# A change to a kernel

A Trainium2 kernel in Tile. Each change is traced through the code before it is run; then its result is given, and at the end why.

## The inputs

The reference program's inputs, by name, type and shape:

~~~text
x: float32 [512, 768]
src: int32 [8704]
dst: int32 [8704]
edge_type_3: int32 [8704]
edge_type_4: int32 [8704]
L0_gnn_W1: float32 [768, 6144]
L0_gnn_a_src1: float32 [8, 768]
L0_gnn_a_dst1: float32 [8, 768]
L0_gnn_b1: float32 [6144]
L0_gnn_W2: float32 [6144, 768]
L0_gnn_a_src2: float32 [1, 768]
L0_gnn_a_dst2: float32 [1, 768]
L0_gnn_b2: float32 [768]
L1_gnn_W1: float32 [3, 768, 768]
L1_gnn_q1: float32 [768, 4]
L1_gnn_k1: float32 [768, 4]
L1_gnn_b1: float32 [768]
L1_gnn_W2: float32 [3, 768, 768]
L1_gnn_q2: float32 [768, 1]
L1_gnn_k2: float32 [768, 1]
L1_gnn_b2: float32 [768]
L2_gnn_W1: float32 [4, 768, 768]
L2_gnn_root1: float32 [768, 768]
L2_gnn_b1: float32 [768]
L2_gnn_W2: float32 [4, 768, 768]
L2_gnn_root2: float32 [768, 768]
L2_gnn_b2: float32 [768]
L2_gnn_W3: float32 [4, 768, 768]
L2_gnn_root3: float32 [768, 768]
L2_gnn_b3: float32 [768]
L3_gnn_W1: float32 [768, 768]
L3_gnn_b1: float32 [768]
L3_gnn_W2: float32 [768, 768]
L3_gnn_b2: float32 [768]
~~~

## The kernel

This version passes the check below. Parts that the changes do not touch are left out, as marked.

~~~python
from contextlib import ExitStack
import concourse.bass as bass
import concourse.tile as tile
from concourse import mybir
from concourse.masks import make_identity
from concourse._compat import with_exitstack
# ... lines 7 to 12 stand in the diff
PSUM = bass.MemoryType.PSUM
P = 128
NEG = -1.0e30
BIG = 3.0e38
SOFT_EPS = 1e-16
LN_EPS = 1e-5
SLOPE = 0.2
@with_exitstack
def gnn_stack_kernel(ctx: ExitStack, tc: tile.TileContext, a: dict, out: bass.AP):
    nc = tc.nc
    N, D = a["x"].shape
    (E,) = a["src"].shape
    NB = N // P
    KC = D // P
    HD = D // 2
    NCH = E // P
# ... lines 29 to 34 stand in the diff
    node = ctx.enter_context(tc.tile_pool(name="node", bufs=1))
    tmp = ctx.enter_context(tc.tile_pool(name="tmp", bufs=2))
    psum = ctx.enter_context(tc.tile_pool(name="psum", bufs=8, space=PSUM))
    def bank(name):
        return psum.tile([P, 512], F32, tag="bank", name=name)
    turn = [0]
    def evacuate(dst, src):
        turn[0] += 1
        if turn[0] % 2:
            nc.scalar.copy(dst, src)
        else:
            nc.vector.tensor_copy(dst, src)
    def load_weight(w, name):
        rows = w.rearrange("(c p) f -> p c f", p=P)
        blocks = []
        for j in range(2):
            t = wpool.tile([P, KC // 2, D], F32, tag="w", name=f"{name}_{j}")
            nc.sync.dma_start(t, rows[:, j * (KC // 2) : (j + 1) * (KC // 2), :])
            blocks += [t[:, c, :] for c in range(KC // 2)]
        return blocks
    def row_on_all(pool, v, name, tag, bufs=None):
        t = pool.tile([P, D], F32, tag=tag, name=name, bufs=bufs)
        nc.gpsimd.dma_start(t, bass.AP(tensor=v.tensor, offset=v.offset, ap=[[0, P], [1, D]]))
        return t
    x = node.tile([P, NB, D], F32, tag="x", name="x")
    edges = {}
    with tc.tile_pool(name="setup", bufs=1) as setup:
        for name in ("src", "dst", "edge_type_3", "edge_type_4"):
            e = setup.tile([P, NCH], I32, tag=name, name=f"{name}_i")
            nc.scalar.dma_start(e, a[name].rearrange("(p c) -> p c", p=P))
            edges[name] = const.tile([P, NCH], F32, tag=name, name=f"{name}_f")
            nc.vector.tensor_copy(edges[name], e)
        nc.sync.dma_start(x, a["x"].rearrange("(b p) d -> p b d", p=P))
        nkeys = max(R3, R4) * N
        keys_i = setup.tile([P, nkeys], I32, tag="keys", name="keys_i")
        nc.gpsimd.iota(keys_i, pattern=[[1, nkeys]], base=0, channel_multiplier=0)
        keys = const.tile([P, nkeys], F16, tag="keys16", name="keys")
        nc.vector.tensor_copy(keys, keys_i)
        ident = const.tile([P, P], F32, tag="ident", name="ident")
# ... lines 74 to 79 stand in the diff
        first, at = {}, 0
        for name in columns:
            k = a[name].shape[0] // P
            nc.gpsimd.dma_start(brow[at : at + k, :], a[name].rearrange("(c p) -> c p", p=P))
            first[name] = at
            at += k
        pb = bank("pb")
        nc.tensor.transpose(pb[:, :nrows], brow, ident[:nrows, :nrows])
        bcols = const.tile([P, nrows], F32, tag="bcols", name="bcols")
# ... lines 89 to 97 stand in the diff
        for c in range(NCH):
            hot_d = pool.tile([P, N], F16, tag="hot_d", name=f"hot_d_{key}_{r}_{c}")
            nc.vector.tensor_scalar(
                hot_d, keys[:, :N], edges["dst"][:, c : c + 1], None, op0=ALU.is_equal
            )
            hot_s = pool.tile([P, N], F16, tag="hot_s", name=f"hot_s_{key}_{r}_{c}")
            nc.vector.tensor_scalar(
                hot_s, keys[:, r * N : (r + 1) * N], edges[key][:, c : c + 1], None,
                op0=ALU.is_equal,
            )
            for b in range(NB):
                nc.tensor.matmul(
                    banks[b], hot_d[:, b * P : (b + 1) * P], hot_s,
                    start=(c == 0), stop=(c == NCH - 1),
                )
        return banks
    def transpose_nodes(dst, rows, b, name):
        for j in range(2):
            pt = bank(f"{name}_t{b}_{j}")
            for i in range(KC // 2):
                c = j * (KC // 2) + i
                nc.tensor.transpose(
                    pt[:, i * P : (i + 1) * P], rows[:, c * P : (c + 1) * P], ident
                )
            evacuate(
                dst[:, j * (KC // 2) : (j + 1) * (KC // 2), b * P : (b + 1) * P],
                pt[:, :HD].rearrange("p (c n) -> p c n", n=P),
            )
    def project(xT, w, b, name):
        halves = []
        for j in range(2):
            ph = bank(f"{name}_{b}_{j}")
            for k in range(KC):
                nc.tensor.matmul(
                    ph[:, :HD], xT[:, k, b * P : (b + 1) * P], w[k][:, j * HD : (j + 1) * HD],
                    start=(k == 0), stop=(k == KC - 1),
                )
            halves.append(ph)
        return halves
    def elu(dst, ps, bias, name):
        ex = tmp.tile([P, N], F32, tag="elu_e", name=f"{name}_e")
        nc.vector.tensor_scalar(ex, ps, bias, 0.0, op0=ALU.add, op1=ALU.min)
        nc.scalar.activation(ex, ex, AF.Exp)
        up = tmp.tile([P, N], F32, tag="elu_r", name=f"{name}_r")
        nc.scalar.activation(up, ps, AF.Relu, bias=bias)
        nc.vector.scalar_tensor_tensor(dst, ex, -1.0, up, op0=ALU.add, op1=ALU.add)
    def softmax_weights(z, mask, cnt, name):
# ... lines 145 to 150 left out
        nc.scalar.activation(z, z, AF.Exp, bias=nmax, scale=-1.0)
# ... lines 152 to 158 left out
    def transpose_weights(dst, z, b, nk, name):
        for g in range(nk // NB):
            pt = bank(f"{name}_{b}_{g}")
            for i in range(NB):
                k = g * NB + i
                nc.tensor.transpose(pt[:, i * P : (i + 1) * P], z[:, k * P : (k + 1) * P], ident)
            evacuate(
                dst[:, g * NB : (g + 1) * NB, b * P : (b + 1) * P],
                pt.rearrange("p (k n) -> p k n", n=P),
            )
# ... lines 169 to 172 left out
    def add_and_norm(halves, b, name):
        y = tmp.tile([P, D], F32, tag="y", name=f"{name}_y{b}")
        stats = small.tile([P, 2, 6], F32, tag="stats", name=f"{name}_stats{b}")
        for j in range(2):
            half = y[:, j * HD : (j + 1) * HD]
            nc.vector.tensor_tensor(
                half, halves[j][:, :HD], x[:, b, j * HD : (j + 1) * HD], op=ALU.add
            )
            nc.vector.bn_stats(stats[:, j, :], half)
        mv = small.tile([P, 2], F32, tag="mv", name=f"{name}_mv{b}")
        nc.vector.bn_aggr(mv, stats)
        rstd = small.tile([P, 1], F32, tag="rstd", name=f"{name}_rstd{b}")
        nc.scalar.activation(rstd, mv[:, 1:2], AF.Sqrt, bias=eps)
        nc.vector.reciprocal(rstd, rstd)
        nc.vector.tensor_scalar(
            x[:, b, :], y, mv[:, 0:1], rstd, op0=ALU.subtract, op1=ALU.mult
        )
    def row_layer_end(lhs, rhs, nk, bias, name, extra=None, nextT=None):
        residual_with_bias(bias)
        for b in range(NB):
            halves = []
            for j in range(2):
                po = bank(f"{name}_o{b}_{j}")
                sl = slice(j * HD, (j + 1) * HD)
                for k in range(nk):
                    nc.tensor.matmul(
                        po[:, :HD], lhs(k, b), rhs(k)[:, sl], start=(k == 0), stop=(k == nk - 1)
                    )
                halves.append(po)
# ... lines 202 to 534 stand in the diff
    "L0_gnn_W2", "L0_gnn_a_src2", "L0_gnn_a_dst2", "L0_gnn_b2",
    "L1_gnn_W1", "L1_gnn_q1", "L1_gnn_k1", "L1_gnn_b1",
    "L1_gnn_W2", "L1_gnn_q2", "L1_gnn_k2", "L1_gnn_b2",
    "L2_gnn_W1", "L2_gnn_root1", "L2_gnn_b1",
    "L2_gnn_W2", "L2_gnn_root2", "L2_gnn_b2",
    "L2_gnn_W3", "L2_gnn_root3", "L2_gnn_b3",
    "L3_gnn_W1", "L3_gnn_b1", "L3_gnn_W2", "L3_gnn_b2",
]
_OUTS = [((512, 768), "float32")]
def kernel(**inputs):
# ... lines 545 to 557 left out
    outs = [
        nc.dram_tensor(f"out_{i}_dram", shape, _mybir.dt.from_np(_np.dtype(dtype)), kind="ExternalOutput").ap()
        for i, (shape, dtype) in enumerate(_OUTS)
# ... lines 561 to 566 left out
~~~

## The check

Each version is built for the chip and then run in the instruction-level simulator with its race detector on. The run must end, and the outputs must be finite and agree with the reference within bounds. A version can fail by a data race, a semaphore race, a deadlock, NaN or inf, wrong values, a read of memory that it has not written, or a refusal by the build. The simulator fills memory that was never written with NaN and refuses most reads of bytes that still belong to an earlier tile. Tile gives a tile its slot at its first write; tiles of one tag take their slots in the order in which the code first writes them, while other ready work may be reordered; a deadlock over slots is found when the kernel is built.

## Change 1, to the kernel above

~~~diff
--- before.py
+++ after.py
@@ -7,6 +7,8 @@
 F32 = mybir.dt.float32
 F16 = mybir.dt.float16
 I32 = mybir.dt.int32
+DIGIT = 3
+MANY = 16384.0
 AF = mybir.ActivationFunctionType
 ALU = mybir.AluOpType
 AX = mybir.AxisListType
@@ -29,6 +31,7 @@
     R3, R4 = a["L1_gnn_W1"].shape[0], a["L2_gnn_W1"].shape[0]
     H0, H1 = a["L0_gnn_a_src1"].shape[0], a["L1_gnn_q1"].shape[1]
     assert N == 512 and D == 768 and E % P == 0 and H1 == 4
+    assert R3 == 3 and R4 == 4 and E < MANY
     const = ctx.enter_context(tc.tile_pool(name="const", bufs=1))
     small = ctx.enter_context(tc.tile_pool(name="small", bufs=4))
     wpool = ctx.enter_context(tc.tile_pool(name="weights", bufs=4))
@@ -74,6 +77,8 @@
         make_identity(nc, ident)
         eps = const.tile([P, 1], F32, tag="eps", name="eps")
         nc.vector.memset(eps, LN_EPS)
+        ones = const.tile([P, 1], F32, tag="ones", name="ones")
+        nc.vector.memset(ones, 1.0)
         columns = ("L0_gnn_b1", "L1_gnn_b1", "L2_gnn_b1", "L2_gnn_b2", "L3_gnn_b1")
         nrows = sum(a[n].shape[0] // P for n in columns)
         brow = setup.tile([nrows, P], F32, tag="brow", name="brow")
@@ -89,9 +94,12 @@
         nc.vector.tensor_copy(bcols, pb[:, :nrows])
     def bias_column(name, c):
         return bcols[:, first[name] + c : first[name] + c + 1]
+    types = {}
     for t in ("edge_type_3", "edge_type_4"):
+        types[t] = edges[t]
+        edges[t] = const.tile([P, NCH], F32, tag=f"{t}_key", name=f"{t}_key")
         nc.vector.scalar_tensor_tensor(
-            edges[t], edges[t], float(N), edges["src"], op0=ALU.mult, op1=ALU.add
+            edges[t], types[t], float(N), edges["src"], op0=ALU.mult, op1=ALU.add
         )
     def count_edges(pool, key, r):
         banks = [bank(f"cnt_{key}_{r}_{b}") for b in range(NB)]
@@ -202,333 +210,435 @@
             add_and_norm(halves, b, name)
             if nextT is not None:
                 transpose_nodes(nextT, x[:, b, :], b, f"{name}_x")
-    c3_stack = ExitStack()
-    c3_pool = c3_stack.enter_context(tc.tile_pool(name="counts3", bufs=1, side="right"))
-    c3 = c3_pool.tile([P, NB, R3, N], F32, tag="c3", name="c3")
     xT = node.tile([P, KC, N], F32, tag="xT", name="xT_0")
     for b in range(NB):
         transpose_nodes(xT, x[:, b, :], b, "x0")
-    with tc.tile_pool(name="hot3", bufs=4) as hot:
+    dram = ctx.enter_context(tc.tile_pool(name="dram", bufs=1, space=bass.MemoryType.DRAM))
+    packed_store = dram.tile([P, NB, N], I32, tag="packed", name="packed_store")
+    flag = const.tile([1, 1], I32, tag="flag", name="flag")
+    def digit(dst, packed, k):
+        nc.vector.tensor_scalar(
+            dst, packed, DIGIT * k, (1 << DIGIT) - 1,
+            op0=ALU.logical_shift_right, op1=ALU.bitwise_and,
+        )
+    with tc.tile_pool(name="pack", bufs=1) as pack, tc.tile_pool(name="hotp", bufs=4) as hot:
+        pairs = {1: (9, 1), 2: (65, 1), 3: (513, 1), 4: (241, 17), 5: (331, 99)}
+        t3, t4 = types["edge_type_3"], types["edge_type_4"]
+        jj = pack.tile([P, NCH], F32, tag="jj", name="jj")
+        low = pack.tile([P, NCH], F32, tag="low", name="low")
+        term = pack.tile([P, NCH], F32, tag="term", name="term")
+        fac = [pack.tile([P, NCH], F32, tag=f"fac{i}", name=f"fac{i}") for i in range(2)]
+        nc.vector.scalar_tensor_tensor(jj, t4, 3.0, t3, op0=ALU.add, op1=ALU.subtract)
+        nc.vector.tensor_scalar(term, t4, float(R4 - 1), None, op0=ALU.is_lt)
+        nc.vector.tensor_tensor(jj, jj, term, op=ALU.mult)
+        nc.vector.tensor_scalar(term, t3, 2.0, 56.0, op0=ALU.is_equal, op1=ALU.mult)
+        nc.vector.tensor_scalar(low, t3, 1.0, 7.0, op0=ALU.is_ge, op1=ALU.mult)
+        nc.vector.scalar_tensor_tensor(low, term, 1.0, low, op0=ALU.add, op1=ALU.add)
+        for i in range(2):
+            nc.vector.memset(fac[i], 1.0)
+            for j, f in pairs.items():
+                if f[i] == 1:
+                    continue
+                nc.vector.tensor_scalar(
+                    term, jj, float(j), float(f[i] - 1), op0=ALU.is_equal, op1=ALU.mult
+                )
+                nc.vector.tensor_add(fac[i], fac[i], term)
+        nc.vector.tensor_mul(fac[0], fac[0], low)
+        banks = [bank(f"pk_{b}") for b in range(NB)]
+        for c in range(NCH):
+            cc = slice(c, c + 1)
+            hot_d = hot.tile([P, N], F16, tag="hot_d", name=f"hot_d_{c}")
+            nc.vector.tensor_scalar(
+                hot_d, keys[:, :N], edges["dst"][:, cc], fac[0][:, cc],
+                op0=ALU.is_equal, op1=ALU.mult,
+            )
+            hot_s = hot.tile([P, N], F16, tag="hot_s", name=f"hot_s_{c}")
+            nc.vector.tensor_scalar(
+                hot_s, keys[:, :N], edges["src"][:, cc], fac[1][:, cc],
+                op0=ALU.is_equal, op1=ALU.mult,
+            )
+            for b in range(NB):
+                nc.tensor.matmul(
+                    banks[b], hot_d[:, b * P : (b + 1) * P], hot_s,
+                    start=(c == 0), stop=(c == NCH - 1),
+                )
+        packed = pack.tile([P, NB, N], I32, tag="packed", name="packed")
+        for b in range(NB):
+            evacuate(packed[:, b, :], banks[b])
+        nc.sync.dma_start(packed_store, packed)
+        d = [pack.tile([P, NB, N], I32, tag=f"d{r}", name=f"d{r}") for r in range(R3)]
         for r in range(R3):
-            for b, ps in enumerate(count_edges(hot, "edge_type_3", r)):
-                nc.scalar.copy(c3[:, b, r, :], ps)
-    def all_types(dst):
-        for b in range(NB):
-            nc.vector.tensor_add(dst[:, b, :], c3[:, b, 0, :], c3[:, b, 1, :])
-            for r in range(2, R3):
-                nc.vector.tensor_add(dst[:, b, :], dst[:, b, :], c3[:, b, r, :])
-    with (
-        tc.tile_pool(name="l0", bufs=1) as l0,
-        tc.tile_pool(name="l0_h", bufs=7) as hpool,
-        tc.tile_pool(name="l0_w", bufs=2) as work,
-    ):
-        ctot = l0.tile([P, NB, N], F32, tag="ctot", name="ctot")
-        mask = l0.tile([P, NB, N], F32, tag="mask", name="mask")
-        all_types(ctot)
-        nc.vector.tensor_scalar(mask, ctot, 0.0, NEG, op0=ALU.is_equal, op1=ALU.mult)
-        h2 = [l0.tile([P, D], F32, tag=f"h2_{b}", name=f"h2_{b}") for b in range(NB)]
-        def attention_rows(src_row, dst_row, name):
-            return [
-                row_on_all(work, v, f"{name}_{s}", "arow", bufs=3)
-                for s, v in (("s", src_row), ("d", dst_row))
-            ]
-        def score_columns(dst, rows, h, b, name):
-            for i, row in enumerate(rows):
-                junk = tmp.tile([P, D], F32, tag="y", name=f"{name}_j{b}_{i}")
-                nc.vector.tensor_tensor_reduce(
-                    out=junk, in0=h, in1=row, scale=1.0, scalar=0.0,
-                    op0=ALU.mult, op1=ALU.add, accum_out=dst[:, i, b : b + 1],
-                )
-        def weights(cols, name):
-            pk = bank(f"{name}_k")
-            for b in range(NB):
-                nc.tensor.transpose(
-                    pk[:, b * P : (b + 1) * P], cols[:, 0, b : b + 1].to_broadcast([P, P]), ident
-                )
-            zs = []
-            for b in range(NB):
-                z = work.tile([P, N], F32, tag="z", name=f"{name}_z{b}", bufs=5)
-                nc.scalar.activation(z, pk, AF.Identity, bias=cols[:, 1, b : b + 1])
-                softmax_weights(z, mask[:, b, :], ctot[:, b, :], f"{name}_{b}")
-                zs.append(z)
-            return zs
-        def transposed(zs, name):
-            wT = work.tile([P, NB, N], F32, tag="wT", name=f"{name}_wT")
-            for b in range(NB):
-                transpose_weights(wT, zs[b], b, NB, f"{name}_wt")
-            return wT
-        class Head:
-            def __init__(self, i):
-                self.i, self.name = i, f"g{i}"
-                self.rows = attention_rows(
-                    a["L0_gnn_a_src1"][i], a["L0_gnn_a_dst1"][i], self.name
-                )
-                self.w = load_weight(a["L0_gnn_W1"][:, i * D : (i + 1) * D], f"{self.name}_w1")
-                self.cols = small.tile([P, 2, NB], F32, tag="cols", name=f"{self.name}_cols")
-                self.h = []
-            def project(self, b):
-                h = hpool.tile([P, D], F32, tag="h", name=f"{self.name}_h{b}")
-                for j, ph in enumerate(project(xT, self.w, b, f"{self.name}_p")):
-                    evacuate(h[:, j * HD : (j + 1) * HD], ph[:, :HD])
-                self.h.append(h)
-                score_columns(self.cols, self.rows, h, b, self.name)
-            def score(self):
-                self.z = weights(self.cols, self.name)
-            def aggregate(self):
-                wT = transposed(self.z, self.name)
-                self.y = []
-                for c in range(KC):
-                    po = bank(f"{self.name}_o{c}")
-                    for k in range(NB):
-                        nc.tensor.matmul(
-                            po, self.h[k][:, c * P : (c + 1) * P], wT[:, k, :],
-                            start=(k == 0), stop=(k == NB - 1),
-                        )
-                    y = work.tile([P, N], F32, tag="y1", name=f"{self.name}_y{c}", bufs=7)
-                    elu(y, po, bias_column("L0_gnn_b1", self.i * KC + c), f"{self.name}_elu{c}")
-                    self.y.append(y)
-            def second(self):
-                w = load_weight(a["L0_gnn_W2"][self.i * D : (self.i + 1) * D, :], f"{self.name}_w2")
-                for b in range(NB):
-                    for j in range(2):
-                        sl = slice(j * HD, (j + 1) * HD)
-                        ph = bank(f"{self.name}_s{b}_{j}")
-                        for k in range(KC):
-                            nc.tensor.matmul(
-                                ph[:, :HD], self.y[k][:, b * P : (b + 1) * P], w[k][:, sl],
-                                start=(k == 0), stop=(k == KC - 1),
-                            )
-                        if self.i == 0:
-                            evacuate(h2[b][:, sl], ph[:, :HD])
-                        else:
-                            nc.vector.tensor_add(h2[b][:, sl], h2[b][:, sl], ph[:, :HD])
-        head = Head(0)
-        for b in range(NB):
-            head.project(b)
-        for i in range(H0):
-            after = Head(i + 1) if i + 1 < H0 else None
-            if after:
-                after.project(0)
-            head.score()
-            if after:
-                after.project(1)
-                after.project(2)
-            head.aggregate()
-            if after:
-                after.project(3)
-            head.second()
-            head = after
-        rows2 = attention_rows(a["L0_gnn_a_src2"][0], a["L0_gnn_a_dst2"][0], "g_last")
-        cols2 = small.tile([P, 2, NB], F32, tag="cols", name="g_last_cols")
-        for b in range(NB):
-            score_columns(cols2, rows2, h2[b], b, "g_last")
-        wT2 = transposed(weights(cols2, "g_last"), "g_last")
-        xT = node.tile([P, KC, N], F32, tag="xT", name="xT_1")
-        row_layer_end(
-            lambda k, b: wT2[:, k, b * P : (b + 1) * P], lambda k: h2[k], NB,
-            a["L0_gnn_b2"], "l0", nextT=xT,
+            digit(d[r], packed, r)
+        total = pack.tile([P, NB, N], F32, tag="total", name="total")
+        nc.vector.tensor_add(total, d[0], d[1])
+        nc.vector.tensor_add(total, total, d[2])
+        seen = pack.tile([P, 2], F32, tag="seen", name="seen")
+        flat = total.rearrange("p b n -> p (b n)")
+        nc.vector.tensor_reduce(seen[:, 0:1], flat, axis=AX.X, op=ALU.add)
+        nc.vector.tensor_reduce(seen[:, 1:2], flat, axis=AX.X, op=ALU.max)
+        nc.vector.tensor_scalar(
+            seen[:, 1:2], seen[:, 1:2], float((1 << DIGIT) - 1), MANY, op0=ALU.is_gt, op1=ALU.mult
         )
-    NK = R3 * NB
-    with (
-        tc.tile_pool(name="l1", bufs=1) as l1,
-        tc.tile_pool(name="l1_w", bufs=2) as work,
-    ):
-        xr = [l1.tile([P, NB, D], F32, tag=f"xr{r}", name=f"xr{r}") for r in range(R3)]
-        def typed_nodes(xT, w, q, k, heads, name):
-            qk = l1.tile([P, KC, 2 * heads], F32, tag=f"qk{heads}", name=f"{name}_qk")
-            nc.gpsimd.dma_start(qk[:, :, :heads], q.rearrange("(c p) h -> p c h", p=P))
-            nc.gpsimd.dma_start(qk[:, :, heads:], k.rearrange("(c p) h -> p c h", p=P))
-            cols = l1.tile([P, R3, NB, 2 * heads], F32, tag=f"cols{heads}", name=f"{name}_cols")
-            def columns(r, b):
-                rT = work.tile([P, KC, P], F32, tag="rT", name=f"{name}_rT{r}_{b}")
-                transpose_nodes(rT, xr[r][:, b, :], 0, f"{name}_{r}_{b}")
-                pc = bank(f"{name}_c{r}_{b}")
-                for c in range(KC):
-                    nc.tensor.matmul(
-                        pc[:, : 2 * heads], rT[:, c, :], qk[:, c, :],
-                        start=(c == 0), stop=(c == KC - 1),
+        nc.vector.tensor_add(seen[:, 0:1], seen[:, 0:1], seen[:, 1:2])
+        pf = bank("pf")
+        nc.tensor.matmul(pf[:1, :1], seen[:, 0:1], ones, start=True, stop=True)
+        nc.vector.tensor_copy(flag, pf[:1, :1])
+    def layers(fits, xT):
+        c3_stack = ExitStack()
+        c3_pool = c3_stack.enter_context(tc.tile_pool(name="counts3", bufs=1, side="right"))
+        c3 = c3_pool.tile([P, NB, R3, N], F32, tag="c3", name="c3")
+        if fits:
+            with tc.tile_pool(name="dig3", bufs=2) as work:
+                packed = work.tile([P, NB, N], I32, tag="packed", name="packed3", bufs=1)
+                nc.sync.dma_start(packed, packed_store)
+                for r in range(R3):
+                    d = work.tile([P, NB, N], I32, tag="d", name=f"d3_{r}")
+                    digit(d, packed, r)
+                    nc.scalar.copy(c3[:, :, r, :], d)
+        else:
+            with tc.tile_pool(name="hot3", bufs=4) as hot:
+                for r in range(R3):
+                    for b, ps in enumerate(count_edges(hot, "edge_type_3", r)):
+                        nc.scalar.copy(c3[:, b, r, :], ps)
+        def all_types(dst):
+            for b in range(NB):
+                nc.vector.tensor_add(dst[:, b, :], c3[:, b, 0, :], c3[:, b, 1, :])
+                for r in range(2, R3):
+                    nc.vector.tensor_add(dst[:, b, :], dst[:, b, :], c3[:, b, r, :])
+        with (
+            tc.tile_pool(name="l0", bufs=1) as l0,
+            tc.tile_pool(name="l0_h", bufs=7) as hpool,
+            tc.tile_pool(name="l0_w", bufs=2) as work,
+        ):
+            ctot = l0.tile([P, NB, N], F32, tag="ctot", name="ctot")
+            mask = l0.tile([P, NB, N], F32, tag="mask", name="mask")
+            all_types(ctot)
+            nc.vector.tensor_scalar(mask, ctot, 0.0, NEG, op0=ALU.is_equal, op1=ALU.mult)
+            h2 = [l0.tile([P, D], F32, tag=f"h2_{b}", name=f"h2_{b}") for b in range(NB)]
+            def attention_rows(src_row, dst_row, name):
+                return [
+                    row_on_all(work, v, f"{name}_{s}", "arow", bufs=3)
+                    for s, v in (("s", src_row), ("d", dst_row))
+                ]
+            def score_columns(dst, rows, h, b, name):
+                for i, row in enumerate(rows):
+                    junk = tmp.tile([P, D], F32, tag="y", name=f"{name}_j{b}_{i}")
+                    nc.vector.tensor_tensor_reduce(
+                        out=junk, in0=h, in1=row, scale=1.0, scalar=0.0,
+                        op0=ALU.mult, op1=ALU.add, accum_out=dst[:, i, b : b + 1],
                     )
-                nc.vector.tensor_copy(cols[:, r, b, :], pc[:, : 2 * heads])
-            late = None
-            for r in range(R3):
-                wr = load_weight(w[r], f"{name}_w{r}")
-                for b in range(NB):
-                    for j, ph in enumerate(project(xT, wr, b, f"{name}_p{r}")):
-                        evacuate(xr[r][:, b, j * HD : (j + 1) * HD], ph[:, :HD])
-                    if late:
-                        columns(*late)
-                    late = r, b
-            columns(*late)
-            return cols
-        def weights(cols, heads, h, name):
-            keys_on_all = work.tile([P, R3, N], F32, tag="kk", name=f"{name}_kk", bufs=1)
-            for r in range(R3):
-                pk = bank(f"{name}_k{r}")
+            def weights(cols, name):
+                pk = bank(f"{name}_k")
                 for b in range(NB):
                     nc.tensor.transpose(
-                        pk[:, b * P : (b + 1) * P],
-                        cols[:, r, b, heads + h : heads + h + 1].to_broadcast([P, P]), ident,
+                        pk[:, b * P : (b + 1) * P], cols[:, 0, b : b + 1].to_broadcast([P, P]), ident
                     )
-                evacuate(keys_on_all[:, r, :], pk)
-            zs = []
-            for b in range(NB):
-                z = work.tile([P, R3 * N], F32, tag="z", name=f"{name}_z{b}", bufs=3)
+                zs = []
+                for b in range(NB):
+                    z = work.tile([P, N], F32, tag="z", name=f"{name}_z{b}", bufs=5)
+                    nc.scalar.activation(z, pk, AF.Identity, bias=cols[:, 1, b : b + 1])
+                    softmax_weights(z, mask[:, b, :], ctot[:, b, :], f"{name}_{b}")
+                    zs.append(z)
+                return zs
+            def transposed(zs, name):
+                wT = work.tile([P, NB, N], F32, tag="wT", name=f"{name}_wT")
+                for b in range(NB):
+                    transpose_weights(wT, zs[b], b, NB, f"{name}_wt")
+                return wT
+            class Head:
+                def __init__(self, i):
+                    self.i, self.name = i, f"g{i}"
+                    self.rows = attention_rows(
+                        a["L0_gnn_a_src1"][i], a["L0_gnn_a_dst1"][i], self.name
+                    )
+                    self.w = load_weight(a["L0_gnn_W1"][:, i * D : (i + 1) * D], f"{self.name}_w1")
+                    self.cols = small.tile([P, 2, NB], F32, tag="cols", name=f"{self.name}_cols")
+                    self.h = []
+                def project(self, b):
+                    h = hpool.tile([P, D], F32, tag="h", name=f"{self.name}_h{b}")
+                    for j, ph in enumerate(project(xT, self.w, b, f"{self.name}_p")):
+                        evacuate(h[:, j * HD : (j + 1) * HD], ph[:, :HD])
+                    self.h.append(h)
+                    score_columns(self.cols, self.rows, h, b, self.name)
+                def score(self):
+                    self.z = weights(self.cols, self.name)
+                def aggregate(self):
+                    wT = transposed(self.z, self.name)
+                    self.y = []
+                    for c in range(KC):
+                        po = bank(f"{self.name}_o{c}")
+                        for k in range(NB):
+                            nc.tensor.matmul(
+                                po, self.h[k][:, c * P : (c + 1) * P], wT[:, k, :],
+                                start=(k == 0), stop=(k == NB - 1),
+                            )
+                        y = work.tile([P, N], F32, tag="y1", name=f"{self.name}_y{c}", bufs=6)
+                        elu(y, po, bias_column("L0_gnn_b1", self.i * KC + c), f"{self.name}_elu{c}")
+                        self.y.append(y)
+                def second(self):
+                    w = load_weight(a["L0_gnn_W2"][self.i * D : (self.i + 1) * D, :], f"{self.name}_w2")
+                    for b in range(NB):
+                        for j in range(2):
+                            sl = slice(j * HD, (j + 1) * HD)
+                            ph = bank(f"{self.name}_s{b}_{j}")
+                            for k in range(KC):
+                                nc.tensor.matmul(
+                                    ph[:, :HD], self.y[k][:, b * P : (b + 1) * P], w[k][:, sl],
+                                    start=(k == 0), stop=(k == KC - 1),
+                                )
+                            if self.i == 0:
+                                evacuate(h2[b][:, sl], ph[:, :HD])
+                            else:
+                                nc.vector.tensor_add(h2[b][:, sl], h2[b][:, sl], ph[:, :HD])
+            head = Head(0)
+            for b in range(NB):
+                head.project(b)
+            for i in range(H0):
+                after = Head(i + 1) if i + 1 < H0 else None
+                if after:
+                    after.project(0)
+                head.score()
+                if after:
+                    after.project(1)
+                    after.project(2)
+                head.aggregate()
+                if after:
+                    after.project(3)
+                head.second()
+                head = after
+            rows2 = attention_rows(a["L0_gnn_a_src2"][0], a["L0_gnn_a_dst2"][0], "g_last")
+            cols2 = small.tile([P, 2, NB], F32, tag="cols", name="g_last_cols")
+            for b in range(NB):
+                score_columns(cols2, rows2, h2[b], b, "g_last")
+            wT2 = transposed(weights(cols2, "g_last"), "g_last")
+            xT = node.tile([P, KC, N], F32, tag="xT", name="xT_1")
+            row_layer_end(
+                lambda k, b: wT2[:, k, b * P : (b + 1) * P], lambda k: h2[k], NB,
+                a["L0_gnn_b2"], "l0", nextT=xT,
+            )
+        NK = R3 * NB
+        with (
+            tc.tile_pool(name="l1", bufs=1) as l1,
+            tc.tile_pool(name="l1_w", bufs=2) as work,
+        ):
+            xr = [l1.tile([P, NB, D], F32, tag=f"xr{r}", name=f"xr{r}") for r in range(R3)]
+            def typed_nodes(xT, w, q, k, heads, name):
+                qk = l1.tile([P, KC, 2 * heads], F32, tag=f"qk{heads}", name=f"{name}_qk")
+                nc.gpsimd.dma_start(qk[:, :, :heads], q.rearrange("(c p) h -> p c h", p=P))
+                nc.gpsimd.dma_start(qk[:, :, heads:], k.rearrange("(c p) h -> p c h", p=P))
+                cols = l1.tile([P, R3, NB, 2 * heads], F32, tag=f"cols{heads}", name=f"{name}_cols")
+                def columns(r, b):
+                    rT = work.tile([P, KC, P], F32, tag="rT", name=f"{name}_rT{r}_{b}")
+                    transpose_nodes(rT, xr[r][:, b, :], 0, f"{name}_{r}_{b}")
+                    pc = bank(f"{name}_c{r}_{b}")
+                    for c in range(KC):
+                        nc.tensor.matmul(
+                            pc[:, : 2 * heads], rT[:, c, :], qk[:, c, :],
+                            start=(c == 0), stop=(c == KC - 1),
+                        )
+                    nc.vector.tensor_copy(cols[:, r, b, :], pc[:, : 2 * heads])
+                late = None
                 for r in range(R3):
+                    wr = load_weight(w[r], f"{name}_w{r}")
+                    for b in range(NB):
+                        for j, ph in enumerate(project(xT, wr, b, f"{name}_p{r}")):
+                            evacuate(xr[r][:, b, j * HD : (j + 1) * HD], ph[:, :HD])
+                        if late:
+                            columns(*late)
+                        late = r, b
+                columns(*late)
+                return cols
+            def weights(cols, heads, h, name):
+                keys_on_all = work.tile([P, R3, N], F32, tag="kk", name=f"{name}_kk", bufs=1)
+                for r in range(R3):
+                    pk = bank(f"{name}_k{r}")
+                    for b in range(NB):
+                        nc.tensor.transpose(
+                            pk[:, b * P : (b + 1) * P],
+                            cols[:, r, b, heads + h : heads + h + 1].to_broadcast([P, P]), ident,
+                        )
+                    evacuate(keys_on_all[:, r, :], pk)
+                zs = []
+                for b in range(NB):
+                    z = work.tile([P, R3 * N], F32, tag="z", name=f"{name}_z{b}", bufs=3)
+                    for r in range(R3):
+                        nc.scalar.activation(
+                            z[:, r * N : (r + 1) * N], keys_on_all[:, r, :], AF.Identity,
+                            bias=cols[:, r, b, h : h + 1],
+                        )
+                    cnt = c3[:, b].rearrange("p r n -> p (r n)")
+                    mask = work.tile([P, R3 * N], F32, tag="mask", name=f"{name}_m{b}", bufs=1)
+                    nc.vector.tensor_scalar(mask, cnt, 0.0, NEG, op0=ALU.is_equal, op1=ALU.mult)
+                    softmax_weights(z, mask, cnt, f"{name}_{b}")
+                    zs.append(z)
+                return zs
+            def transposed(zs, name):
+                wT = work.tile([P, NK, N], F32, tag="wT", name=f"{name}_wT", bufs=1)
+                for b in range(NB):
+                    transpose_weights(wT, zs[b], b, NK, f"{name}_wt")
+                return wT
+            cols = typed_nodes(xT, a["L1_gnn_W1"], a["L1_gnn_q1"], a["L1_gnn_k1"], H1, "r1")
+            xT = node.tile([P, KC, N], F32, tag="xT", name="xT_1b")
+            open_banks = {}
+            def aggregate(h, wT):
+                lo, hi = h * (D // H1), (h + 1) * (D // H1)
+                while lo < hi:
+                    c, p0 = divmod(lo, P)
+                    m = min(P - p0, hi - lo)
+                    if c not in open_banks:
+                        open_banks[c] = bank(f"r1_o{c}")
+                    for k in range(NK):
+                        r, b = divmod(k, NB)
+                        nc.tensor.matmul(
+                            open_banks[c][p0 : p0 + m, :], xr[r][:, b, lo : lo + m], wT[:, k, :],
+                            start=(k == 0), stop=(k == NK - 1),
+                        )
+                    if p0 + m == P:
+                        elu(xT[:, c, :], open_banks.pop(c), bias_column("L1_gnn_b1", c), f"r1_elu{c}")
+                    lo += m
+            wT = transposed(weights(cols, H1, 0, "r1_0"), "r1_0")
+            for h in range(H1):
+                zs = weights(cols, H1, h + 1, f"r1_{h + 1}") if h + 1 < H1 else None
+                aggregate(h, wT)
+                if zs:
+                    wT = transposed(zs, f"r1_{h + 1}")
+            cols = typed_nodes(xT, a["L1_gnn_W2"], a["L1_gnn_q2"], a["L1_gnn_k2"], 1, "r2")
+            wT = transposed(weights(cols, 1, 0, "r2"), "r2")
+            xT = node.tile([P, KC, N], F32, tag="xT", name="xT_2")
+            row_layer_end(
+                lambda k, b: wT[:, k, b * P : (b + 1) * P],
+                lambda k: xr[k // NB][:, k % NB, :], NK,
+                a["L1_gnn_b2"], "l1", nextT=xT,
+            )
+        adj_stack = ExitStack()
+        adj_pool = adj_stack.enter_context(tc.tile_pool(name="adj", bufs=1))
+        adj = adj_pool.tile([P, NB, N], F32, tag="adj", name="adj")
+        all_types(adj)
+        for b in range(NB):
+            diag = adj[:, b, b * P : (b + 1) * P]
+            nc.vector.tensor_add(diag, diag, ident)
+        c3_stack.close()
+        with ExitStack() as l2_stack:
+            l2_m = l2_stack.enter_context(tc.tile_pool(name="l2_m", bufs=1))
+            mT = l2_m.tile([P, R4, NB, N], F32, tag="mT", name="mT")
+            with tc.tile_pool(name="cnt4", bufs=2) as work, tc.tile_pool(name="hot4", bufs=4) as hot:
+                def mean_matrix(r, cnt):
+                    deg = small.tile([P, NB], F32, tag="deg", name=f"deg{r}")
+                    nc.vector.tensor_reduce(deg, cnt, axis=AX.X, op=ALU.add)
+                    nc.vector.tensor_scalar_max(deg, deg, 1.0)
+                    nc.vector.reciprocal(deg, deg)
+                    for b in range(NB):
+                        nc.vector.tensor_scalar_mul(cnt[:, b, :], cnt[:, b, :], deg[:, b : b + 1])
+                    for b in range(NB):
+                        transpose_weights(mT[:, r], cnt[:, b, :], b, NB, f"mt{r}")
+                late = None
+                if fits:
+                    rest = work.tile([P, NB, N], F32, tag="rest", name="rest", bufs=1)
+                    packed = work.tile([P, NB, N], I32, tag="packed", name="packed4", bufs=1)
+                    nc.sync.dma_start(packed, packed_store)
+                for r in range(R4):
+                    cnt = work.tile([P, NB, N], F32, tag="cnt", name=f"cnt4_{r}")
+                    if not fits:
+                        banks = count_edges(hot, "edge_type_4", r)
+                        for b in range(NB):
+                            nc.scalar.copy(cnt[:, b, :], banks[b])
+                    elif r < R4 - 1:
+                        d = work.tile([P, NB, N], I32, tag="d", name=f"d4_{r}")
+                        digit(d, packed, R3 + r)
+                        nc.scalar.copy(cnt, d)
+                        nc.vector.tensor_sub(rest, rest if r else adj, cnt)
+                    else:
+                        cnt = rest
+                        for b in range(NB):
+                            diag = rest[:, b, b * P : (b + 1) * P]
+                            nc.vector.tensor_sub(diag, diag, ident)
+                    if late:
+                        mean_matrix(*late)
+                    late = r, cnt
+                mean_matrix(*late)
+            l2 = l2_stack.enter_context(tc.tile_pool(name="l2", bufs=1))
+            def typed_nodes(xT, w, name):
+                h = []
+                for r in range(R4):
+                    wr = load_weight(w[r], f"{name}_w{r}")
+                    hr = l2.tile([P, NB, D], F32, tag=f"h{r}", name=f"{name}_h{r}")
+                    for b in range(NB):
+                        for j, ph in enumerate(project(xT, wr, b, f"{name}_p{r}")):
+                            evacuate(hr[:, b, j * HD : (j + 1) * HD], ph[:, :HD])
+                    h.append(hr)
+                return h
+            NK4 = R4 * NB
+            cur = xT
+            for i in (1, 2):
+                name = f"c{i}"
+                h = typed_nodes(cur, a[f"L2_gnn_W{i}"], name)
+                root = load_weight(a[f"L2_gnn_root{i}"], f"{name}_root")
+                new = l2.tile([P, KC, N], F32, tag=f"yT{i}", name=f"yT{i}")
+                for c in range(KC):
+                    po = bank(f"{name}_o{c}")
+                    cs = slice(c * P, (c + 1) * P)
+                    for k in range(KC):
+                        nc.tensor.matmul(po, root[k][:, cs], cur[:, k, :], start=(k == 0), stop=False)
+                    for k in range(NK4):
+                        r, b = divmod(k, NB)
+                        nc.tensor.matmul(
+                            po, h[r][:, b, cs], mT[:, r, b, :], start=False, stop=(k == NK4 - 1)
+                        )
                     nc.scalar.activation(
-                        z[:, r * N : (r + 1) * N], keys_on_all[:, r, :], AF.Identity,
-                        bias=cols[:, r, b, h : h + 1],
+                        new[:, c, :], po, AF.Relu, bias=bias_column(f"L2_gnn_b{i}", c)
                     )
-                cnt = c3[:, b].rearrange("p r n -> p (r n)")
-                mask = work.tile([P, R3 * N], F32, tag="mask", name=f"{name}_m{b}", bufs=1)
-                nc.vector.tensor_scalar(mask, cnt, 0.0, NEG, op0=ALU.is_equal, op1=ALU.mult)
-                softmax_weights(z, mask, cnt, f"{name}_{b}")
-                zs.append(z)
-            return zs
-        def transposed(zs, name):
-            wT = work.tile([P, NK, N], F32, tag="wT", name=f"{name}_wT", bufs=1)
-            for b in range(NB):
-                transpose_weights(wT, zs[b], b, NK, f"{name}_wt")
-            return wT
-        cols = typed_nodes(xT, a["L1_gnn_W1"], a["L1_gnn_q1"], a["L1_gnn_k1"], H1, "r1")
-        xT = node.tile([P, KC, N], F32, tag="xT", name="xT_1b")
-        open_banks = {}
-        def aggregate(h, wT):
-            lo, hi = h * (D // H1), (h + 1) * (D // H1)
-            while lo < hi:
-                c, p0 = divmod(lo, P)
-                m = min(P - p0, hi - lo)
-                if c not in open_banks:
-                    open_banks[c] = bank(f"r1_o{c}")
-                for k in range(NK):
-                    r, b = divmod(k, NB)
+                cur = new
+            h = typed_nodes(cur, a["L2_gnn_W3"], "c3")
+            root = load_weight(a["L2_gnn_root3"], "c3_root")
+            xT = node.tile([P, KC, N], F32, tag="xT", name="xT_3")
+            def left(k, b):
+                bs = slice(b * P, (b + 1) * P)
+                return cur[:, k, bs] if k < KC else mT[:, (k - KC) // NB, (k - KC) % NB, bs]
+            def right(k):
+                return root[k] if k < KC else h[(k - KC) // NB][:, (k - KC) % NB, :]
+            row_layer_end(left, right, KC + NK4, a["L2_gnn_b3"], "l2", nextT=xT)
+        with tc.tile_pool(name="l3", bufs=1) as l3:
+            dinv = l3.tile([P, NB], F32, tag="dinv", name="dinv")
+            nc.vector.tensor_reduce(dinv, adj, axis=AX.X, op=ALU.add)
+            nc.scalar.activation(dinv, dinv, AF.Sqrt)
+            nc.vector.reciprocal(dinv, dinv)
+            for b in range(NB):
+                nc.vector.tensor_scalar_mul(adj[:, b, :], adj[:, b, :], dinv[:, b : b + 1])
+            aT = l3.tile([P, NB, N], F32, tag="aT", name="aT")
+            def scaled_nodes(xT, w, name):
+                w = load_weight(w, f"{name}_w")
+                h = l3.tile([P, NB, D], F32, tag=f"{name}_h", name=f"{name}_h")
+                for b in range(NB):
+                    for j, ph in enumerate(project(xT, w, b, f"{name}_p")):
+                        nc.vector.tensor_scalar_mul(
+                            h[:, b, j * HD : (j + 1) * HD], ph[:, :HD], dinv[:, b : b + 1]
+                        )
+                return h
+            h = scaled_nodes(xT, a["L3_gnn_W1"], "d1")
+            for b in range(NB):
+                transpose_weights(aT, adj[:, b, :], b, NB, "at")
+            yT = l3.tile([P, KC, N], F32, tag="yT", name="d_yT")
+            for c in range(KC):
+                po = bank(f"d1_o{c}")
+                for k in range(NB):
                     nc.tensor.matmul(
-                        open_banks[c][p0 : p0 + m, :], xr[r][:, b, lo : lo + m], wT[:, k, :],
-                        start=(k == 0), stop=(k == NK - 1),
+                        po, h[:, k, c * P : (c + 1) * P], aT[:, k, :],
+                        start=(k == 0), stop=(k == NB - 1),
                     )
-                if p0 + m == P:
-                    elu(xT[:, c, :], open_banks.pop(c), bias_column("L1_gnn_b1", c), f"r1_elu{c}")
-                lo += m
-        wT = transposed(weights(cols, H1, 0, "r1_0"), "r1_0")
-        for h in range(H1):
-            zs = weights(cols, H1, h + 1, f"r1_{h + 1}") if h + 1 < H1 else None
-            aggregate(h, wT)
-            if zs:
-                wT = transposed(zs, f"r1_{h + 1}")
-        cols = typed_nodes(xT, a["L1_gnn_W2"], a["L1_gnn_q2"], a["L1_gnn_k2"], 1, "r2")
-        wT = transposed(weights(cols, 1, 0, "r2"), "r2")
-        xT = node.tile([P, KC, N], F32, tag="xT", name="xT_2")
-        row_layer_end(
-            lambda k, b: wT[:, k, b * P : (b + 1) * P],
-            lambda k: xr[k // NB][:, k % NB, :], NK,
-            a["L1_gnn_b2"], "l1", nextT=xT,
-        )
-    adj_pool = ctx.enter_context(tc.tile_pool(name="adj", bufs=1))
-    adj = adj_pool.tile([P, NB, N], F32, tag="adj", name="adj")
-    all_types(adj)
-    for b in range(NB):
-        diag = adj[:, b, b * P : (b + 1) * P]
-        nc.vector.tensor_add(diag, diag, ident)
-    c3_stack.close()
-    with ExitStack() as l2_stack:
-        l2_m = l2_stack.enter_context(tc.tile_pool(name="l2_m", bufs=1))
-        mT = l2_m.tile([P, R4, NB, N], F32, tag="mT", name="mT")
-        with tc.tile_pool(name="cnt4", bufs=2) as work, tc.tile_pool(name="hot4", bufs=4) as hot:
-            def mean_matrix(r, cnt):
-                deg = small.tile([P, NB], F32, tag="deg", name=f"deg{r}")
-                nc.vector.tensor_reduce(deg, cnt, axis=AX.X, op=ALU.add)
-                nc.vector.tensor_scalar_max(deg, deg, 1.0)
-                nc.vector.reciprocal(deg, deg)
-                for b in range(NB):
-                    nc.vector.tensor_scalar_mul(cnt[:, b, :], cnt[:, b, :], deg[:, b : b + 1])
-                for b in range(NB):
-                    transpose_weights(mT[:, r], cnt[:, b, :], b, NB, f"mt{r}")
-            late = None
-            for r in range(R4):
-                banks = count_edges(hot, "edge_type_4", r)
-                if late:
-                    mean_matrix(*late)
-                cnt = work.tile([P, NB, N], F32, tag="cnt", name=f"cnt4_{r}")
-                for b in range(NB):
-                    nc.scalar.copy(cnt[:, b, :], banks[b])
-                late = r, cnt
-            mean_matrix(*late)
-        l2 = l2_stack.enter_context(tc.tile_pool(name="l2", bufs=1))
-        def typed_nodes(xT, w, name):
-            h = []
-            for r in range(R4):
-                wr = load_weight(w[r], f"{name}_w{r}")
-                hr = l2.tile([P, NB, D], F32, tag=f"h{r}", name=f"{name}_h{r}")
-                for b in range(NB):
-                    for j, ph in enumerate(project(xT, wr, b, f"{name}_p{r}")):
-                        evacuate(hr[:, b, j * HD : (j + 1) * HD], ph[:, :HD])
-                h.append(hr)
-            return h
-        NK4 = R4 * NB
-        cur = xT
-        for i in (1, 2):
-            name = f"c{i}"
-            h = typed_nodes(cur, a[f"L2_gnn_W{i}"], name)
-            root = load_weight(a[f"L2_gnn_root{i}"], f"{name}_root")
-            new = l2.tile([P, KC, N], F32, tag=f"yT{i}", name=f"yT{i}")
-            for c in range(KC):
-                po = bank(f"{name}_o{c}")
-                cs = slice(c * P, (c + 1) * P)
-                for k in range(KC):
-                    nc.tensor.matmul(po, root[k][:, cs], cur[:, k, :], start=(k == 0), stop=False)
-                for k in range(NK4):
-                    r, b = divmod(k, NB)
-                    nc.tensor.matmul(
-                        po, h[r][:, b, cs], mT[:, r, b, :], start=False, stop=(k == NK4 - 1)
-                    )
-                nc.scalar.activation(
-                    new[:, c, :], po, AF.Relu, bias=bias_column(f"L2_gnn_b{i}", c)
-                )
-            cur = new
-        h = typed_nodes(cur, a["L2_gnn_W3"], "c3")
-        root = load_weight(a["L2_gnn_root3"], "c3_root")
-        xT = node.tile([P, KC, N], F32, tag="xT", name="xT_3")
-        def left(k, b):
-            bs = slice(b * P, (b + 1) * P)
-            return cur[:, k, bs] if k < KC else mT[:, (k - KC) // NB, (k - KC) % NB, bs]
-        def right(k):
-            return root[k] if k < KC else h[(k - KC) // NB][:, (k - KC) % NB, :]
-        row_layer_end(left, right, KC + NK4, a["L2_gnn_b3"], "l2", nextT=xT)
-    with tc.tile_pool(name="l3", bufs=1) as l3:
-        dinv = l3.tile([P, NB], F32, tag="dinv", name="dinv")
-        nc.vector.tensor_reduce(dinv, adj, axis=AX.X, op=ALU.add)
-        nc.scalar.activation(dinv, dinv, AF.Sqrt)
-        nc.vector.reciprocal(dinv, dinv)
-        for b in range(NB):
-            nc.vector.tensor_scalar_mul(adj[:, b, :], adj[:, b, :], dinv[:, b : b + 1])
-        aT = l3.tile([P, NB, N], F32, tag="aT", name="aT")
-        def scaled_nodes(xT, w, name):
-            w = load_weight(w, f"{name}_w")
-            h = l3.tile([P, NB, D], F32, tag=f"{name}_h", name=f"{name}_h")
-            for b in range(NB):
-                for j, ph in enumerate(project(xT, w, b, f"{name}_p")):
-                    nc.vector.tensor_scalar_mul(
-                        h[:, b, j * HD : (j + 1) * HD], ph[:, :HD], dinv[:, b : b + 1]
-                    )
-            return h
-        h = scaled_nodes(xT, a["L3_gnn_W1"], "d1")
-        for b in range(NB):
-            transpose_weights(aT, adj[:, b, :], b, NB, "at")
-        yT = l3.tile([P, KC, N], F32, tag="yT", name="d_yT")
-        for c in range(KC):
-            po = bank(f"d1_o{c}")
-            for k in range(NB):
-                nc.tensor.matmul(
-                    po, h[:, k, c * P : (c + 1) * P], aT[:, k, :],
-                    start=(k == 0), stop=(k == NB - 1),
-                )
-            nc.scalar.activation(yT[:, c, :], po, AF.Relu, bias=bias_column("L3_gnn_b1", c))
-        h = scaled_nodes(yT, a["L3_gnn_W2"], "d2")
-        row_layer_end(
-            lambda k, b: aT[:, k, b * P : (b + 1) * P], lambda k: h[:, k, :], NB,
-            a["L3_gnn_b2"], "l3",
-        )
-        for b in range(NB):
-            nc.sync.dma_start(out[b * P : (b + 1) * P, :], x[:, b, :])
+                nc.scalar.activation(yT[:, c, :], po, AF.Relu, bias=bias_column("L3_gnn_b1", c))
+            h = scaled_nodes(yT, a["L3_gnn_W2"], "d2")
+            row_layer_end(
+                lambda k, b: aT[:, k, b * P : (b + 1) * P], lambda k: h[:, k, :], NB,
+                a["L3_gnn_b2"], "l3",
+            )
+            for b in range(NB):
+                nc.sync.dma_start(out[b * P : (b + 1) * P, :], x[:, b, :])
+        adj_stack.close()
+    ok = nc.values_load(flag, min_val=0, max_val=1 << 24)
+    with tc.If(ok == E) as cmp:
+        layers(True, xT)
+    with cmp.Else():
+        layers(False, xT)
 _INS = [
     "x", "src", "dst", "edge_type_3", "edge_type_4",
     "L0_gnn_W1", "L0_gnn_a_src1", "L0_gnn_a_dst1", "L0_gnn_b1",
~~~

### Trace

1. The diff, hunk by hunk.
 - Constants `DIGIT = 3`, `MANY = 16384.0`, and an assert on R3, R4 and E.
 - `ones`, a [128,1] F32 const tile set by memset.
 - `types[t]` keeps the raw edge types; `edges[t]` becomes a new const tile `{t}_key`.
 - The c3 pool and the hot3 counting move into `layers`. `xT_0` (node, tag "xT") is still filled before them.
 - New packing block: DRAM tile `packed_store`, `flag`, pools `pack` and `hotp`, four banks `pk_b` and one bank `pf`.
 - `layers(fits, xT)` holds layers 0 to 3. c3 and the type-4 counts come either from digits or from matmuls. "y1" goes from 7 slots to 6.
 - `values_load(flag)`, then `tc.If(ok == E)` calls `layers(True, xT)` and `cmp.Else()` calls `layers(False, xT)`.

2. Who writes `types` and the keys? `types[t] = edges[t]` holds the tile filled by `nc.vector.tensor_copy(edges[name], e)`. The new key tile is written by `scalar_tensor_tensor` from `types[t]` and `edges["src"]`. Tags `edge_type_3` and `edge_type_3_key` differ, so no slot is shared. `ones` is written before `pf` reads it. Names and bytes agree.

3. Does the factor arithmetic encode the digits?
 - An edge should add 8^t3 + 8^(3+t4) for t4 < 3, which is 8^t3 (1 + 8^j) with j = 3 + t4 - t3, from 1 to 5.
 - The pairs give 9, 65, 513, 241*17 = 4097 and 331*99 = 32769, each equal to 1 + 8^j.
 - `low` gives 1 for t3=0, 1+7 = 8 for t3=1, and 1+7+56 = 64 for t3=2.
 - For t4=3, `jj` is multiplied by 0, both factors stay 1, and only 8^t3 is added.
 - The largest fac[0] is 513*64 = 32832 (t3=2, j=3), below the F16 maximum, and 513 fits in 11 significant bits. 331, 241*8 and 99 fit too.
 Every one-hot value is exact in F16.

4. Is the accumulation exact, and does the flag catch overflow? Six digits of at most 7 stay below 2^18, exact in fp32. `pk_b` takes four whole banks with `start=(c == 0)`, one group per bank. The Trainium skill's PSUM page says a first matmul clears the bits of its whole bank, so separate banks keep the groups apart. The `evacuate` calls read the finished banks under Tile's dependencies and convert integers to I32. `digit` shifts by 0, 3, 6 and so on and masks with 7; the skill's page on DVE scalar operands says shifts and ANDs in raw-bit mode are exact on the 32-bit lane. A cell total of at most 7 keeps the type-4 digits at most 7 as well. A carry out of digits 0 or 1 loses 7, and one out of digit 2 loses 8, so the sum falls short of E; a total above 7 adds 16384, and E < 16384. The branch condition is sound.

5. Type-4 counts in the digit path. Trip r=0: `rest = adj - cnt`, and adj holds all edges plus the identity. Trip r=1: rest loses type 1, then `mean_matrix` scales cnt_0, after its subtraction. Trip r=3: `cnt = rest`, the identity is removed from the diagonal, and then type 2 is scaled. The result is type 3. "cnt" has 2 slots: cnt4_0 is last read in trip 1 and cnt4_2 is first written in trip 2, so it closes. The cnt4_3 tile of the digit path is never written and never takes a slot.

6. Does "y1" at 6 slots jam? `aggregate` writes KC = 6 tiles per head, and `second` of that head reads all six before the next head's `aggregate` appears. Head 1's y0 waits for `second` of head 0, which needs only w2 blocks, banks and h2. The slots come back.

7. Space. The l0 region loses 2 KiB of y1; const gains only small tiles. `pack` holds 8 + 24 + 8 KiB plus small ones and closes before the layer pools. cnt4 grows by 8 (rest), 8 (packed) and 16 (d) KiB at a point where c3 (24 KiB) is already closed. No limit comes into view.

8. Is `packed_store` ordered? One DMA writes it before the If and reads come inside; it is a tile of a DRAM pool, so Tile tracks the pair.

9. Which tiles cross the branch boundary? `x`, const tiles, `packed_store` and xT_0. `x`, the const tiles and `packed_store` keep one tile for the whole kernel. `xT` is different: `node` has `bufs=1`, and "xT" is one tag with one slot of 6*512*4 = 12 KiB per partition. xT_0 takes it at `transpose_nodes(xT, x[:, b, :], b, "x0")`.
 - In `layers(True, xT)`, heads read xT_0, then `xT = node.tile(..., tag="xT", name="xT_1")` is written by `row_layer_end(..., nextT=xT)`. Next follow xT_1b, xT_2 and xT_3 in the same slot.
 - The rebinding is local to `layers`; the outer name still means xT_0. So `layers(False, xT)` passes xT_0 again, and `Head.project` reads it through `project(xT, self.w, b, ...)`.

10. Does anything let xT_1 have the slot while Else readers of xT_0 remain? Tile releases a tile only after all its accessors, and the accessors of xT_0 include the matmuls traced in the Else body. First writes of one tag go in code order: xT_0, xT_1 (If), xT_1b, xT_2, xT_3.
 - xT_1's first write waits for the release of xT_0.
 - That release waits for the Else head projections.
 - The If block, its Else included, is scheduled as one unit, so that release cannot come before the whole block, with xT_1 in it, is done.
 The cycle is closed at slot count 1. That only one branch runs does not enter: no printed line copies xT_0 or gives it a second slot, and slots are assigned while the kernel is built.

11. Could the other shared tags jam the same way? Tags "w", "y", "cols", "bank" and "stats" are written and read wholly inside one call of `layers` or, for some tiles of "bank", before the branch, so no tile of theirs is held from the If into the Else. Only xT_0 spans both bodies.

12. Weighing. The packing arithmetic, flag, digit extraction and slot counts inside one branch hold. The one fault is xT_0, read in the Else after its single slot is wanted by xT_1 in the If. It does not depend on a schedule and is met at build time, before any value is computed. The builder might instead give the slot away at the If, which is less likely under the stated slot rules. The forecast is a slot deadlock found by the build.

Verdict before the run: it deadlocks (chance of passing: 12 in 100).

### Result

The version deadlocked.

~~~text
DeadlockException: Deadlock detected!
Tile r1_w2_0_3767 (needed by I-3768, InstDMACopy from kernel.py::55) is waiting for a slot of tag 'w' of pool 'weights' (bufs=4); all of that tag's slots are held by r1_w0_0_3498, r1_w0_1_3500, r1_w1_0_3623, r1_w1_1_3625.
Tile xT_1_3347 (needed by I-3380, InstTensorCopy from kernel.py::47) is waiting for a slot of tag 'xT' of pool 'node' (bufs=1); all of that tag's slots are held by xT_0_122.
Tile r1_0_m1_3968 (needed by I-3969, InstTensorScalarPtr from kernel.py::471) is waiting for a slot of tag 'mask' of pool 'l1_w' (bufs=1); all of that tag's slots are held by r1_0_m0_3954.
Tile bias_row_7251 (needed by I-7252, InstDMACopy from kernel.py::60) is waiting for a slot of tag 'row' of pool 'tmp' (bufs=1); all of that tag's slots are held by bias_row_6760.
If the tiles on a line above must be live at the same time, raise bufs= for their tag or give some of them another tag.
  line 672, in kernel: with _tile.TileContext(nc) as tc:
~~~

## Trying a fix

Step 10 found this fault: `xT_1_3347` waits for the one slot of tag 'xT', held by `xT_0_122`. The other lines wait later in the same body. Each branch needs its own `xT_0`; a second tag would cost 12 KiB where layers 0 and 1 are nearly full.

~~~diff
--- before.py
+++ after.py
@@ -211,7 +211,4 @@
             if nextT is not None:
                 transpose_nodes(nextT, x[:, b, :], b, f"{name}_x")
-    xT = node.tile([P, KC, N], F32, tag="xT", name="xT_0")
-    for b in range(NB):
-        transpose_nodes(xT, x[:, b, :], b, "x0")
     dram = ctx.enter_context(tc.tile_pool(name="dram", bufs=1, space=bass.MemoryType.DRAM))
     packed_store = dram.tile([P, NB, N], I32, tag="packed", name="packed_store")
@@ -284,5 +281,8 @@
         nc.tensor.matmul(pf[:1, :1], seen[:, 0:1], ones, start=True, stop=True)
         nc.vector.tensor_copy(flag, pf[:1, :1])
-    def layers(fits, xT):
+    def layers(fits):
+        xT = node.tile([P, KC, N], F32, tag="xT", name="xT_0")
+        for b in range(NB):
+            transpose_nodes(xT, x[:, b, :], b, "x0")
         c3_stack = ExitStack()
         c3_pool = c3_stack.enter_context(tc.tile_pool(name="counts3", bufs=1, side="right"))
@@ -637,7 +637,7 @@
     ok = nc.values_load(flag, min_val=0, max_val=1 << 24)
     with tc.If(ok == E) as cmp:
-        layers(True, xT)
+        layers(True)
     with cmp.Else():
-        layers(False, xT)
+        layers(False)
 _INS = [
     "x", "src", "dst", "edge_type_3", "edge_type_4",
~~~

Every tile of tag "xT" is now written and last read within one call of `layers`, so `xT_1` waits only for projections of its own branch. `x` is still unmodified at entry to whichever branch runs, and no SBUF is added. The remaining risk is a fault that the deadlock hid: the integer digit instructions, or ordering around the branch. Chance of passing: 74 in 100.

The patched version passed the check.

The run confirms that the patched version builds and passes, so the deadlock is gone; it was not run on a chip. The patch cures the fault: each body now writes and reads its own `xT_0`. It gives up doing the first transposes of `x` beside the packing, since they now come after the flag is loaded, and writes them out in both bodies. A second tag was not tried. "The other lines wait later in the same body" rests for the bias rows on the left-out lines of `residual_with_bias`.

## Why change 1 failed

The rule is Tile's: a tile keeps its slot until all its accessors are done, and an If block is scheduled as one unit. A tile that the Else still reads can therefore not give up its only slot to a tile first written inside the If. In the passing kernel the same single slot was safe because there was no branch: the last reader of each "xT" tile could finish before the next one needed the slot.

On a chip. The build stops while the instructions are being ordered, so no program exists and nothing reaches a chip.

The trace in hindsight. Steps 9 and 10 decided it, and the message names the pair of tiles that they predicted.

Step 11 cleared "w" as a cause; the message lists 'w' as waiting, but its holders `r1_w0` and `r1_w1` are read by the matmuls of `project`, which also read `xT_1`, so that wait follows from the one on 'xT'. Step 7 left the space total unsummed; the patched version, which adds no tile in SBUF beyond those of the change, was built and passed. Step 12's doubt, that the builder might give the slot away, is settled: it does not.

To carry over. When straight-line code is turned into a function called in both an If and its Else, check every tile written before the branch that the Else reads: it holds its slot through the whole If, so if its tag has no other slot and the If writes a new tile of that tag, the build deadlocks.
